# A change to a kernel

A Trainium2 kernel in raw Bass. Each change is traced through the code before it is run; then its result is given, and at the end why.

## The inputs

From the reference program:

~~~python
kernel_name = 'mk_cond_resid_d2_seqx_r4_212a3d'
~~~

The reference program's inputs, by name, type and shape:

~~~text
x: float32 [64, 64, 512]
cond_2048: float32 [64, 512]
L0_cond_W_ih: float32 [512, 1536]
L0_cond_W_hh: float32 [512, 1536]
L0_cond_b_ih: float32 [1536]
L0_cond_b_hh: float32 [1536]
L1_cond_coupling: float32 [512, 512]
L1_cond_bias: float32 [512]
~~~

## The kernel

This version passes the check below. Parts that the changes do not touch are left out, as marked.

~~~python
from contextlib import ExitStack
import concourse.bass as bass
from concourse import mybir
P = 128
F32 = mybir.dt.float32
F16 = mybir.dt.float16
BF16 = mybir.dt.bfloat16
I32 = mybir.dt.int32
ALU = mybir.AluOpType
ACT = mybir.ActivationFunctionType
AX = mybir.AxisListType
RED_MAX = bass.bass_isa.ReduceOp.max
DT = 0.01
EPSILON = 0.08
ALPHA = 0.7
BETA = 0.8
CLAMP = 20.0
HALF = DT / 2
DRIFT = HALF * EPSILON
B_STEP = DRIFT * BETA
STAGE_DT = (HALF, HALF, DT, DT / 6)
OWN = (1.0 + HALF, HALF, DT, 1.0 / 3 + DT / 6)
B_MAX = BETA * CLAMP - ALPHA
B_MIN = -BETA * CLAMP - ALPHA
CHUNK = 4
SLOTS = 4
X_SLOTS = 12
PIECES = 2
MAG_WHH, MAG_COND, MAG_CPL = 0, 1, 2
AHEAD = 9
SIZES_AHEAD = 14
TANH_SCALE = 2.0 ** 15
def gru_rk4_kernel(nc, x_in, cond_in, wih_in, whh_in, cpl_in, bih_in, bhh_in, bias_in, out):
    T, _, _ = x_in.shape
    K = 4
    B = 64
    KB = K * B
    M3 = 12
    assert T % CHUNK == 0 and T >= 4 * CHUNK
# ... lines 40 to 45 stand in the diff
            return ctx.enter_context(nc.sbuf_tensor(name, shape, dt))
        def bank(name):
            return ctx.enter_context(nc.psum_tensor(name, [P, 512], F32))
        def sem(name):
            return ctx.enter_context(nc.semaphore(name))
        wih_hi = sb("wih_hi", [P, K, 1536], F16)
        wih_lo = sb("wih_lo", [P, K, 1536], F16)
        whh_hi = sb("whh_hi", [P, K, 1536], F16)
        whh_lo = sb("whh_lo", [P, K, 1536], F16)
        cpl_hi = sb("cpl_hi", [P, K, 512], F16)
        cpl_lo = sb("cpl_lo", [P, K, 512], F16)
        whh_raw = sb("whh_raw", [P, K * 1536])
        cpl_raw = sb("cpl_raw", [P, K * 512])
        gi = [sb(f"gi{i}", [P, M3, CHUNK, B]) for i in range(2)]
        ring = sb("ring", [P, SLOTS, KB])
        xs_raw = sb("xs_raw", [P, X_SLOTS, KB])
        xs_hi = [sb(f"xs_hi{i}", [P, CHUNK, K, B], F16) for i in range(2)]
        xs_lo = [sb(f"xs_lo{i}", [P, CHUNK, K, B], F16) for i in range(2)]
        xs_scaled = sb("xs_scaled", [P, 2, KB])
        ones = sb("ones", [P, P], BF16)
# ... lines 66 to 68 left out
        gi_unscale = sb("gi_unscale", [P, T // CHUNK])
        wih_sizes = sb("wih_sizes", [P, K], BF16)
        wih_pow2 = sb("wih_pow2", [P, 1])
        wih_scale = sb("wih_scale", [P, 1])
        bih = sb("bih", [P, M3])
        bhh = sb("bhh", [P, M3])
        gi_bias = sb("gi_bias", [P, M3])
# ... lines 76 to 78 left out
        mags = sb("mags", [P, 3])
        allmags = sb("allmags", [P, 3])
        pow2 = sb("pow2", [P, 3])
        scale = sb("scale", [P, 3])
# ... lines 83 to 89 left out
        th_hi = sb("th_hi", [P, KB], F16)
        th_lo = sb("th_lo", [P, KB], F16)
        cube = sb("cube", [P, KB])
# ... lines 93 to 95 left out
        b_state = sb("b_state", [P, KB])
# ... lines 97 to 101 left out
        e1 = sb("e1", [P, KB])
        h = sb("h", [P, KB])
        h_hi = sb("h_hi", [P, KB], F16)
        h_lo = sb("h_lo", [P, KB], F16)
        rz = sb("rz", [P, 2 * KB])
        n_in = sb("n_in", [P, KB])
        n_gate = sb("n_gate", [P, KB])
        h_minus_n = sb("h_minus_n", [P, KB])
# ... lines 110 to 115 stand in the diff
        ps_gi = [bank(f"ps_gi{i}") for i in range(PIECES)]
        ps_act = bank("ps_act")
        ps_own = bank("ps_own")
# ... lines 119 to 129 stand in the diff
        stored = [sem(f"stored{i}") for i in range(SLOTS)]
        wih_hi_ready = sem("wih_hi_ready")
        wih_lo_ready = sem("wih_lo_ready")
        mags_ready = sem("mags_ready")
        allmags_ready = sem("allmags_ready")
        consts_ready = sem("consts_ready")
        max_steps = sem("max_steps")
        whh_scaling = sem("whh_scaling")
        cpl_scaling = sem("cpl_scaling")
        whh_hi_ready = sem("whh_hi_ready")
        whh_lo_ready = sem("whh_lo_ready")
        cpl_hi_ready = sem("cpl_hi_ready")
        cpl_lo_ready = sem("cpl_lo_ready")
        gi_bias_ready = sem("gi_bias_ready")
        n_bias_ready = sem("n_bias_ready")
        xs_hi_ready = sem("xs_hi_ready")
        xs_lo_ready = sem("xs_lo_ready")
        xs_scaled_ready = sem("xs_scaled_ready")
        ones_ready = sem("ones_ready")
        x_size_ready = sem("x_size_ready")
        wih_size_ready = sem("wih_size_ready")
        size_summed = sem("size_summed")
        x_scaling = sem("x_scaling")
# ... lines 153 to 159 stand in the diff
        n_summed = sem("n_summed")
        rz_ready = sem("rz_ready")
        n_rh_ready = sem("n_rh_ready")
        n_in_ready = sem("n_in_ready")
# ... lines 164 to 182 left out
        th_hi_ready = sem("th_hi_ready")
        th_lo_ready = sem("th_lo_ready")
        sq_ready = sem("sq_ready")
        cube_ready = sem("cube_ready")
# ... lines 187 to 196 left out
        def wait(eng, s, value):
            if value > 0:
                eng.wait_ge(s, value)
        def rounds(u):
            return 16 * (u // SLOTS + 1)
        def x_slot(u):
            return (u - SLOTS) % X_SLOTS
        def x_rounds(u):
            return 16 * ((u - SLOTS) // X_SLOTS + 1)
        def sums_of(c):
            return c + 1 if c == 0 else c + 2
        def sizes_chunk(t):
            if t == 0:
# ... lines 210 to 221 stand in the diff
            return (t + AHEAD,) if t + AHEAD < T else ()
        def projects(t):
            return 1 <= t and first_piece(t) < LAST_PIECE
        def first_piece(t):
            return FIRST_PIECES + 3 * (t - 1)
# ... lines 227 to 248 stand in the diff
                if before < 2 * CHUNK:
                    sp.wait_ge(xs_lo_ready, before + 1)
                else:
                    sp.wait_ge(xs_scaled_ready, before - 2 * CHUNK + 1)
                sp.dma_start(xs_raw[:, x_slot(u), :], x_in[u, :, :]).then_inc(xs_loaded[x_slot(u)], 16)
            for u in range(SLOTS + X_SLOTS, 2 * CHUNK + X_SLOTS):
                refill_xs(u)
            def step(t):
# ... lines 257 to 259 left out
                if 1 <= t <= T - SLOTS:
                    slot = (t - 1) % SLOTS
                    sp.wait_ge(stored[slot], rounds(t - 1))
                    sp.dma_start(ring[:, slot, :], x_in[t - 1 + SLOTS, :, :]).then_inc(x_loaded[slot], 16)
                sp.wait_ge(out_ready, t + 1)
                sp.dma_start(out[t, :, :], ring[:, t % SLOTS, :]).then_inc(stored[t % SLOTS], 16)
# ... lines 266 to 270 left out
        def _(pe):
            def product(ps, cols, w_hi, w_lo, w_cols, v_hi, v_lo, done, first=0, end=None, before_lo=None):
                count = 3 * cols * K
                for n in range(first, count if end is None else end):
                    part, r = divmod(n, cols * K)
# ... lines 276 to 306 left out
            def sum_over_partitions(sums, sizes, count):
                for i in range(count):
                    mm = nc.tensor.matmul(sums, ones[:, :], sizes[:, i:i + 1], start=False, stop=(i == count - 1),
                                          skip_group_check=True)
                mm.then_inc(size_summed, 1)
            def sum_x_sizes(c, sums):
                pe.wait_ge(x_size_ready, CHUNK * (c + 1))
                sum_over_partitions(sums, x_sizes[:, CHUNK * c:CHUNK * (c + 1)], CHUNK)
            def project(first, lo, hi):
                for n in range(lo, hi):
                    i, r = divmod(n, 3 * K)
                    k, part = divmod(r, 3)
# ... lines 319 to 380 stand in the diff
                more_gates = t + 2 < T
                more_pieces = projects(t)
                first = first_piece(t)
                coupling(t, 0)
# ... lines 385 to 390 stand in the diff
                    project(first, 0, 18)
                coupling(t, 1)
                if t == 0:
                    project(M3 + 2, 0, 4 * 3 * K)
                if more_pieces:
                    project(first, 18, 36)
# ... lines 397 to 406 left out
        def _(act):
            def split_x_hi(u):
                c, half = u // CHUNK, u // CHUNK % 2
                if u < SLOTS:
                    act.wait_ge(x_loaded[u], 16)
                    src = ring[:, u, :]
                else:
                    act.wait_ge(xs_loaded[x_slot(u)], x_rounds(u))
                    src = xs_raw[:, x_slot(u), :]
                act.wait_ge(x_scaling, 4 * c + 3)
                if u >= 2 * CHUNK:
                    act.wait_ge(gi_summed, M3 * (c - 1))
                nc.scalar.activation(xs_hi[half][:, u % CHUNK, :, :].rearrange("p k b -> p (k b)"), src, ACT.Copy,
                                     scale=x_scale[:, c:c + 1]).then_inc(xs_hi_ready, 1)
                if u >= 2 * CHUNK:
                    if u >= 2 * CHUNK + 2:
                        act.wait_ge(xs_lo_ready, u - 1)
# ... lines 424 to 443 stand in the diff
                nc.scalar.activation(rz[:, :], ps_rz[:, :], ACT.Tanh, scale=half_unscale[:, 0:1]).then_inc(rz_ready, 1)
            def split_h_hi(u):
                act.wait_ge(h_ready, u + 1)
                nc.scalar.activation(h_hi[:, :], h[:, :], ACT.Copy, scale=scale[:, MAG_COND:MAG_COND + 1]).then_inc(h_hi_ready, 1)
            def gate_n(u):
                act.wait_ge(n_in_ready, u + 1)
                nc.scalar.activation(n_gate[:, :], n_in[:, :], ACT.Tanh).then_inc(n_gate_ready, 1)
            def gate_z(u):
                act.wait_ge(rz_ready, u + 1)
                wait(act, z_part_ready, u)
                nc.scalar.activation(z_gate[:, :], rz[:, KB:2 * KB], ACT.Identity, bias=half[:, 0:1],
                                     scale=0.5).then_inc(z_gate_ready, 1)
            def sum_sizes(dst, src, scratch):
                nc.scalar.activation(scratch, src, ACT.Abs, accum_out=dst).then_inc(sums_ready, 1)
            def seed_e1(u):
                act.wait_ge(e1_raw_ready, u + 1)
                nc.scalar.activation(ps_rk[0][:, 0:KB], e1_raw[:, :], ACT.Copy, scale=rk_scale[:, 0:1]).then_inc(e1_seeded, 1)
            def scale_e1(u):
                act.wait_ge(e1_raw_ready, u + 1)
                nc.scalar.activation(e1[:, :], e1_raw[:, :], ACT.Copy, scale=rk_scale[:, 0:1]).then_inc(e1_ready, 1)
            def keep_b(t):
                wait(act, b_ready, t)
                nc.scalar.activation(b_kept[:, :], b_state[:, :], ACT.Copy, scale=1.0 - B_STEP / 3).then_inc(b_kept_ready, 1)
            def tanh(t, s):
                wait(act, q_ready, 4 * t + s)
                nc.scalar.activation(th, q[:, s, :], ACT.Tanh).then_inc(th_ready, 1)
            def tanh_hi(t, s):
                act.wait_ge(th_ready, 4 * t + s + 1)
                nc.scalar.activation(th_hi[:, :], th, ACT.Copy, scale=TANH_SCALE).then_inc(th_hi_ready, 1)
            def square(t, s):
                nc.scalar.activation(sq, q[:, s, :], ACT.Square,
                                     scale=(STAGE_DT[s] / 3) ** 0.5).then_inc(sq_ready, 1)
            def split_whh_hi(k):
                nc.scalar.activation(whh_hi[:, k, :], whh_raw[:, k * 1536:(k + 1) * 1536], ACT.Copy,
                                     scale=scale[:, MAG_WHH:MAG_WHH + 1]).then_inc(whh_hi_ready, 1)
# ... lines 479 to 484 stand in the diff
            for k in range(K):
                raw = gi[k // 2][:, :, :, :].rearrange("p m j b -> p (m j b)")
                nc.scalar.activation(wih_hi[:, k, :], raw[:, k % 2 * 1536:(k % 2 + 1) * 1536], ACT.Copy,
                                     scale=wih_scale[:, 0:1]).then_inc(wih_hi_ready, 1)
# ... lines 489 to 536 stand in the diff
                more_pieces = projects(t)
                first = first_piece(t)
                if t > 0:
                    tanh(t, 0)
                    tanh_hi(t, 0)
                    square(t, 0)
                if more_cells:
                    gate_rz(t + 1)
                if more_gates:
                    seed_rz(t + 2)
                tanh(t, 1)
                tanh_hi(t, 1)
                square(t, 1)
                if more_cells:
                    gate_n(t + 1)
# ... lines 552 to 557 stand in the diff
                    store_gi(M3 + 2)
                    store_gi(M3 + 3)
                tanh(t, 2)
                tanh_hi(t, 2)
                square(t, 2)
                if more_cells:
                    split_h_hi(t + 1)
# ... lines 565 to 584 left out
        def _(dve):
            def fma(dst, a, c, b, done, op1=ALU.add):
                nc.vector.scalar_tensor_tensor(out=dst, in0=a, scalar=c, in1=b, op0=ALU.mult, op1=op1).then_inc(done, 1)
            def tt(dst, a, b, op, done):
                nc.vector.tensor_tensor(dst, a, b, op).then_inc(done, 1)
            def cell_n_rh(u):
                dve.wait_ge(n_summed, u + 1)
                dve.wait_ge(rz_ready, u + 1)
                nc.vector.scalar_tensor_tensor(out=part, in0=rz[:, 0:KB], scalar=1.0, in1=ps_n[:, 0:KB],
# ... lines 594 to 600 stand in the diff
                dve.wait_ge(h_minus_n_ready, u + 1)
                nc.vector.scalar_tensor_tensor(out=z_part[:, :], in0=rz[:, KB:2 * KB], scalar=1.0, in1=h_minus_n[:, :],
                                               op0=ALU.add, op1=ALU.mult).then_inc(z_part_ready, 1)
            def cell_h(u):
                dve.wait_ge(z_part_ready, u + 1)
                fma(h[:, :], z_part[:, :], 0.5, n_gate[:, :], h_ready)
# ... lines 607 to 612 stand in the diff
                    src = ring[:, u, :]
                else:
                    dve.wait_ge(xs_loaded[x_slot(u)], x_rounds(u))
                    src = xs_raw[:, x_slot(u), :]
                largest(x_sizes[:, u:u + 1], src, x_size_ready)
            def scale_x(c, i):
                power = x_pow2[:, c:c + 1]
                sums = ps_own[:, 0:1] if c == 1 else size_sums[:, c:c + 1]
                if i == 0:
                    dve.wait_ge(size_summed, sums_of(c))
                    nc.vector.tensor_scalar(power, sums, 2.0 ** -60, 2.0 ** -14, op0=ALU.max,
                                            op1=ALU.mult).then_inc(x_scaling, 1)
                elif i == 1:
                    dve.wait_ge(x_scaling, 4 * c + 1)
                    nc.vector.tensor_scalar(power.bitcast(I32), power.bitcast(I32), 0x7F800000, None,
                                            op0=ALU.bitwise_and).then_inc(x_scaling, 1)
                elif i == 2:
                    dve.wait_ge(x_scaling, 4 * c + 2)
                    nc.vector.reciprocal(x_scale[:, c:c + 1], power).then_inc(x_scaling, 1)
                else:
                    dve.wait_ge(wih_scaling, 2)
                    nc.vector.tensor_tensor(gi_unscale[:, c:c + 1], power, wih_pow2[:, :], ALU.mult).then_inc(x_scaling, 1)
            def split_x_lo(u):
                c, half = u // CHUNK, u // CHUNK % 2
                dve.wait_ge(xs_hi_ready, u + 1)
                src = ring[:, u, :] if u < SLOTS else xs_raw[:, x_slot(u), :]
                fma(xs_lo[half][:, u % CHUNK, :, :].rearrange("p k b -> p (k b)"), src, x_scale[:, c:c + 1],
                    xs_hi[half][:, u % CHUNK, :, :].rearrange("p k b -> p (k b)"), xs_lo_ready, ALU.subtract)
            def largest(dst, src, done):
                nc.vector.tensor_reduce(dst, src, AX.X, ALU.max, apply_absolute_value=True).then_inc(done, 1)
            def powers(lo, hi, done):
                nc.vector.tensor_scalar(pow2[:, lo:hi].bitcast(I32), mags[:, lo:hi].bitcast(I32), 0x7F800000, None,
                                        op0=ALU.bitwise_and).then_inc(done, 1)
                dve.wait_ge(done, 3 if hi - lo > 1 else 2)
                nc.vector.tensor_scalar(pow2[:, lo:hi], pow2[:, lo:hi], 2.0 ** -14, None, op0=ALU.mult).then_inc(done, 1)
                dve.wait_ge(done, 4 if hi - lo > 1 else 3)
                nc.vector.reciprocal(scale[:, lo:hi], pow2[:, lo:hi]).then_inc(done, 1)
# ... lines 650 to 670 stand in the diff
            dve.wait_ge(wih_scaling, 1)
            nc.vector.tensor_scalar(wih_pow2[:, :].bitcast(I32), wih_pow2[:, :].bitcast(I32), 0x7F800000, None,
# ... lines 673 to 695 stand in the diff
            nc.vector.tensor_scalar(mags[:, MAG_COND:MAG_COND + 1], allmags[:, MAG_COND:MAG_COND + 1], 1.0, None,
                                    op0=ALU.max).then_inc(whh_scaling, 1)
            dve.wait_ge(whh_scaling, 2)
            powers(MAG_WHH, MAG_COND + 1, whh_scaling)
            dve.wait_ge(whh_scaling, 5)
            nc.vector.tensor_tensor(gh_scale[:, :], scale[:, MAG_WHH:MAG_WHH + 1], scale[:, MAG_COND:MAG_COND + 1],
                                    ALU.mult).then_inc(whh_scaling, 1)
            nc.vector.tensor_tensor(half_unscale[:, :], pow2[:, MAG_WHH:MAG_WHH + 1], pow2[:, MAG_COND:MAG_COND + 1],
# ... lines 704 to 727 stand in the diff
            dve.wait_ge(cpl_scaling, 1)
            powers(MAG_CPL, MAG_CPL + 1, cpl_scaling)
            dve.wait_ge(cpl_scaling, 4)
            nc.vector.tensor_scalar(rk_scale[:, :], scale[:, MAG_CPL:MAG_CPL + 1], TANH_SCALE, None,
                                    op0=ALU.mult).then_inc(cpl_scaling, 1)
            for s in range(4):
                nc.vector.tensor_scalar(rk_unscale[:, s:s + 1], pow2[:, MAG_CPL:MAG_CPL + 1], STAGE_DT[s] / TANH_SCALE, None,
                                        op0=ALU.mult).then_inc(cpl_scaling, 1)
            dve.wait_ge(cpl_scaling, 5)
# ... lines 737 to 756 stand in the diff
                    tt(base[:, :], q[:, 0, :], part, ALU.subtract, base_ready)
                else:
                    dve.wait_ge(q_sum_ready, t + 1)
                    fma(base[:, :], q_sum[:, :], 1.0 / 3, part, base_ready, ALU.subtract)
            def stage_q(t, s):
                dve.wait_ge(rk_summed, 4 * t + s + 1)
                if s == 0:
                    dve.wait_ge(cube_ready, 4 * t + 1)
# ... lines 765 to 807 left out
            def end_q_sum(t):
                dve.wait_ge(q_step_ready, t + 1)
                dve.wait_ge(q_ready, 4 * t + 2)
                fma(q_sum[:, :], q[:, 2, :], 2.0, q_step[:, :], q_sum_ready)
            def end_b(t):
                dve.wait_ge(b_sum_ready, 3 * t + 3)
                dve.wait_ge(q_ready, 4 * t + 3)
                fma(b_raw[:, :], q[:, 3, :], B_STEP / 3, y_b, b_raw_ready)
# ... lines 816 to 845 stand in the diff
                    stage_y(t, 0)
                seed_e(t, 1)
                sum_b(t, 0)
                if t > 0:
                    split_tanh_lo(t, 0)
                    stage_cube(t, 0)
                if more_cells and t > 0:
                    cell_n_rh(t + 1)
                stage_b(t, 0)
                stage_q(t, 0)
# ... lines 856 to 861 stand in the diff
                if t > 0:
                    stage_y(t, 1)
                    seed_e(t, 2)
                split_tanh_lo(t, 1)
                stage_cube(t, 1)
# ... lines 867 to 908 left out
            def split_x_lo(u):
                pool.wait_ge(xs_hi_ready, u + 1)
                pool.wait_ge(xs_scaled_ready, u - 2 * CHUNK + 1)
                half = u // CHUNK % 2
                subtract(xs_lo[half][:, u % CHUNK, :, :].rearrange("p k b -> p (k b)"), xs_scaled[:, u % 2, :],
                         xs_hi[half][:, u % CHUNK, :, :].rearrange("p k b -> p (k b)"), xs_lo_ready)
# ... lines 915 to 964 left out
def kernel(x, cond_2048, L0_cond_W_ih, L0_cond_W_hh, L0_cond_b_ih, L0_cond_b_hh, L1_cond_coupling, L1_cond_bias):
# ... lines 966 to 970 left out
    NB, T, D = x.shape
    K = D // 128
# ... lines 973 to 991 left out
~~~

## The check

Each version is built for the chip and then run in the instruction-level simulator with its race detector on. The run must end, and the outputs must be finite and agree with the reference within bounds. A version can fail by a data race, a semaphore race, a deadlock, NaN or inf, wrong values, a read of memory that it has not written, or a refusal by the build. The simulator fills memory that was never written with NaN and refuses most reads of bytes that still belong to an earlier tile. The race detector takes semaphore waits and drains, with what follows from them, as order. Queue order serves between TensorE's matmuls and transposes, except in the row-tile case below; on another engine it does not order a compute instruction's write after an earlier compute instruction's read, whatever the distance. It also counts as data races, when nothing orders them, two engines on one PSUM bank and 32-partition quadrant, reads included; two matmuls from different row tiles of one tiling mode into one bank and quadrant; and two Pool instructions in which different Q7 cores both read or both write the same 16 partitions, the cores being counted from each operand's start partition. A wait on an engine's compute instruction covers its earlier compute instructions. Most reads of SBUF or PSUM bytes last written under another tensor's name are refused, padding included.

## Change 1, to the kernel above

~~~diff
--- before.py
+++ after.py
@@ -40,6 +40,7 @@
     assert M3 == 3 * CHUNK
     LAST_PIECE = T // CHUNK * M3
     FIRST_PIECES = M3 + 6
+    BY_DVE = 4
     ctx = ExitStack()
     with ctx:
         def sb(name, shape, dt=F32):
@@ -110,6 +111,7 @@
         z_part = sb("z_part", [P, KB])
         z_gate = sb("z_gate", [P, KB])
         half = sb("half", [P, 1])
+        zeros = xs_lo[1][:, 0:2, :, :].rearrange("p j k b -> p (j k b)")
         ps_rk = [bank(f"ps_rk{i}") for i in range(2)]
         ps_rz = bank("ps_rz")
         ps_n = bank("ps_n")
@@ -119,11 +121,15 @@
         th, sq = ps_act[:, 0:KB], ps_act[:, KB:2 * KB]
         y_b, part = ps_own[:, 0:KB], ps_own[:, KB:2 * KB]
         size_sums = ps_rk[1][:, 300:300 + T // CHUNK + 1]
-        start_banks = [ps_n, ps_act] + ps_gi + ps_rk
+        half_rz = [ps_rz[:, 0:KB], ps_rz[:, KB:2 * KB]]
+        start_places = [ps_rk[0][:, 0:KB], ps_rk[1][:, 0:KB], ps_gi[0][:, 0:KB], ps_gi[1][:, 0:KB]] + half_rz + [ps_n[:, 0:KB]]
+        start_places = start_places + start_places[0:4] + start_places[0:1]
+        FIRST_ROUND = 7
         wih_loaded = [sem(f"wih_loaded{k}") for k in range(K)]
         whh_loaded = [sem(f"whh_loaded{k}") for k in range(K)]
         cpl_loaded = sem("cpl_loaded")
         cond_loaded = sem("cond_loaded")
+        h_loaded = sem("h_loaded")
         bias_loaded = sem("bias_loaded")
         x_loaded = [sem(f"x_loaded{i}") for i in range(SLOTS)]
         xs_loaded = [sem(f"xs_loaded{i}") for i in range(X_SLOTS)]
@@ -153,7 +159,8 @@
         wih_scaling = sem("wih_scaling")
         gi_summed = sem("gi_summed")
         gi_ready = sem("gi_ready")
-        rz_marked = sem("rz_marked")
+        gi_first_ready = sem("gi_first_ready")
+        zeros_ready = sem("zeros_ready")
         rz_seeded = sem("rz_seeded")
         n_seeded = sem("n_seeded")
         rz_summed = sem("rz_summed")
@@ -210,12 +217,10 @@
                 return 2
             c, rest = divmod(t + 10, CHUNK)
             return c if rest == 0 and c < T // CHUNK else None
-        def piece_bank(g):
-            if g < M3:
-                return start_banks[g % len(start_banks)], max(0, g - len(start_banks) + 1)
-            if g < M3 + PIECES:
-                return ps_gi[g % PIECES], g - 3
-            return ps_gi[g % PIECES], g - PIECES + 1
+        def piece_place(g):
+            return start_places[g] if g < M3 else ps_gi[g % PIECES][:, 0:KB]
+        def stored_pieces(n):
+            return n - BY_DVE
         def splits_x(t):
             if t < 3:
                 return ((), (8, 9), (10, 11))[t]
@@ -227,22 +232,20 @@
         block = ctx.enter_context(nc.Block())
         @block.sync
         def _(sp):
+            sp.dma_start(q[:, 0, :], cond_in).then_inc(cond_loaded, 16)
             for u in range(SLOTS):
                 sp.dma_start(ring[:, u, :], x_in[u, :, :]).then_inc(x_loaded[u], 16)
             for k in range(K):
                 raw = gi[k // 2][:, :, :, :].rearrange("p m j b -> p (m j b)")
                 sp.dma_start(raw[:, k % 2 * 1536:(k % 2 + 1) * 1536], wih_in[:, k, :]).then_inc(wih_loaded[k], 16)
-            for u in range(SLOTS, 2 * SLOTS):
-                sp.dma_start(xs_raw[:, x_slot(u), :], x_in[u, :, :]).then_inc(xs_loaded[x_slot(u)], 16)
             sp.dma_start(bih[:, :], bih_in).then_inc(bias_loaded, 16)
             sp.dma_start(bhh[:, :], bhh_in).then_inc(bias_loaded, 16)
             sp.dma_start(rk_bias[:, :], bias_in).then_inc(bias_loaded, 16)
-            sp.dma_start(q[:, 0, :], cond_in).then_inc(cond_loaded, 16)
-            sp.dma_start(h[:, :], cond_in).then_inc(cond_loaded, 16)
+            sp.dma_start(h[:, :], cond_in).then_inc(h_loaded, 16)
             for k in range(K):
                 sp.dma_start(whh_raw[:, k * 1536:(k + 1) * 1536], whh_in[:, k * 1536:(k + 1) * 1536]).then_inc(whh_loaded[k], 16)
             sp.dma_start(cpl_raw[:, :], cpl_in).then_inc(cpl_loaded, 16)
-            for u in range(2 * SLOTS, SLOTS + X_SLOTS):
+            for u in range(SLOTS, SLOTS + X_SLOTS):
                 sp.dma_start(xs_raw[:, x_slot(u), :], x_in[u, :, :]).then_inc(xs_loaded[x_slot(u)], 16)
             def refill_xs(u):
                 before = u - X_SLOTS
@@ -319,62 +322,102 @@
                     g = first + i
                     m = g % M3
                     par = g // M3 % 2
-                    ps, stored_first = piece_bank(g)
+                    ps = piece_place(g)
                     if r == 0:
-                        pe.wait_ge(gi_ready, stored_first)
+                        pe.wait_ge(gi_ready, stored_pieces(g - PIECES + 1))
                     if part == 2:
                         w, v = wih_lo, xs_hi[par]
                     else:
                         w, v = wih_hi, (xs_hi, xs_lo)[part][par]
-                    last = nc.tensor.matmul(ps[:, 0:CHUNK * B].rearrange("p (j b) -> p j b", j=CHUNK),
+                    last = nc.tensor.matmul(ps.rearrange("p (j b) -> p j b", j=CHUNK),
                                             w[:, k, m * P:(m + 1) * P], v[:, :, k, :],
                                             start=(r == 0), stop=(r == 3 * K - 1))
                     if r == 3 * K - 1:
                         last.then_inc(gi_summed, 1)
+            def keep_busy(ps, operand, count):
+                for _ in range(count):
+                    nc.tensor.matmul(ps, operand[:, 0:P], operand, start=True, stop=True)
+            pe.wait_ge(zeros_ready, 1)
+            keep_busy(ps_rz[:, :], zeros, 1)
             pe.wait_ge(ones_ready, 3)
             sum_x_sizes(0, size_sums[:, 0:1])
-            pe.wait_ge(wih_size_ready, K)
-            sum_over_partitions(size_sums[:, T // CHUNK:T // CHUNK + 1], wih_sizes[:, :], K)
-            pe.wait_ge(xs_hi_ready, CHUNK)
-            pe.wait_ge(wih_hi_ready, 1)
-            nc.tensor.matmul(ps_rz[:, :], wih_hi[:, 0, 0:P], xs_hi[0][:, 0:2, :, :].rearrange("p j k b -> p (j k b)"),
-                             start=True, stop=True).then_inc(rz_marked, 1)
-            pe.wait_ge(xs_lo_ready, CHUNK)
+            wih_sum = size_sums[:, T // CHUNK:T // CHUNK + 1]
             for k in range(K):
-                for part in range(3):
-                    if part == 0:
-                        pe.wait_ge(wih_hi_ready, k + 1)
-                    if part == 2:
-                        pe.wait_ge(wih_lo_ready, k + 1)
-                    w, v = (wih_lo if part == 2 else wih_hi), (xs_lo[0] if part == 1 else xs_hi[0])
-                    for m, ps in enumerate(start_banks):
-                        last = nc.tensor.matmul(ps[:, 0:CHUNK * B].rearrange("p (j b) -> p j b", j=CHUNK),
+                pe.wait_ge(wih_size_ready, k + 1)
+                mm = nc.tensor.matmul(wih_sum, ones[:, :], wih_sizes[:, k:k + 1], start=False, stop=(k == K - 1),
+                                      skip_group_check=True)
+                if k == K - 1:
+                    mm.then_inc(size_summed, 1)
+                keep_busy(ps_gi[0][:, :], zeros, 6)
+            def first_round(k, part):
+                if part == 0:
+                    pe.wait_ge(wih_hi_ready, k + 1)
+                if part == 2:
+                    pe.wait_ge(wih_lo_ready, k + 1)
+                w, v = (wih_lo if part == 2 else wih_hi), (xs_lo[0] if part == 1 else xs_hi[0])
+                for m in range(FIRST_ROUND):
+                    in_rz = 4 <= m < 6
+                    last = nc.tensor.matmul(start_places[m].rearrange("p (j b) -> p j b", j=CHUNK),
+                                            w[:, k, m * P:(m + 1) * P], v[:, :, k, :],
+                                            start=(k == 0 and part == 0 and not in_rz), stop=(k == K - 1 and part == 2),
+                                            skip_group_check=in_rz)
+                    if k == K - 1 and part == 2:
+                        last.then_inc(gi_summed, 1)
+            def second_round(m):
+                for k in range(K):
+                    for part in range(3):
+                        w, v = (wih_lo if part == 2 else wih_hi), (xs_lo[0] if part == 1 else xs_hi[0])
+                        last = nc.tensor.matmul(start_places[m].rearrange("p (j b) -> p j b", j=CHUNK),
                                                 w[:, k, m * P:(m + 1) * P], v[:, :, k, :],
                                                 start=(k == 0 and part == 0), stop=(k == K - 1 and part == 2))
-                        if k == K - 1 and part == 2:
-                            last.then_inc(gi_summed, 1)
-            project(len(start_banks), 0, (M3 - len(start_banks)) * 3 * K)
+                last.then_inc(gi_summed, 1)
+            def first_gates(k, w, v, last):
+                for m in range(M3):
+                    ps, col = (ps_rz, m) if m < 2 * K else (ps_n, m - 2 * K)
+                    mm = nc.tensor.matmul(ps[:, col * B:(col + 1) * B], w[:, k, m * P:(m + 1) * P],
+                                          v[:, k * B:(k + 1) * B], start=False, stop=last, skip_group_check=True)
+                    if last and m in (2 * K - 1, M3 - 1):
+                        mm.then_inc(rz_summed if m < 2 * K else n_summed, 1)
+            pe.wait_ge(xs_hi_ready, CHUNK)
+            first_round(0, 0)
+            pe.wait_ge(xs_lo_ready, CHUNK)
+            first_round(0, 1)
+            first_round(1, 0)
+            first_round(1, 1)
+            first_round(0, 2)
+            first_round(2, 0)
+            first_round(2, 1)
+            first_round(1, 2)
+            first_round(3, 0)
+            first_round(3, 1)
+            first_round(2, 2)
+            first_round(3, 2)
+            pe.wait_ge(gi_first_ready, 1)
+            second_round(7)
+            pe.wait_ge(gi_first_ready, 2)
+            second_round(8)
+            pe.wait_ge(gi_ready, 1)
+            second_round(9)
+            pe.wait_ge(gi_ready, 2)
+            second_round(10)
             sum_x_sizes(1, ps_own[:, 0:1])
+            pe.wait_ge(gi_ready, 6)
+            second_round(11)
             pe.wait_ge(h_hi_ready, 1)
             pe.wait_ge(h_lo_ready, 1)
             pe.wait_ge(rz_seeded, 1)
             pe.wait_ge(n_seeded, 1)
-            for part, w, v in ((0, whh_hi, h_hi), (1, whh_hi, h_lo), (2, whh_lo, h_hi)):
-                for k in range(K):
-                    if part == 0:
-                        pe.wait_ge(whh_hi_ready, k + 1)
-                    if part == 2:
-                        pe.wait_ge(whh_lo_ready, k + 1)
-                    for m in range(M3):
-                        ps, col = (ps_rz, m) if m < 2 * K else (ps_n, m - 2 * K)
-                        last = nc.tensor.matmul(ps[:, col * B:(col + 1) * B], w[:, k, m * P:(m + 1) * P],
-                                                v[:, k * B:(k + 1) * B], start=False,
-                                                stop=(part == 2 and k == K - 1), skip_group_check=True)
-                        if part == 2 and k == K - 1 and m in (2 * K - 1, M3 - 1):
-                            last.then_inc(rz_summed if m < 2 * K else n_summed, 1)
-            pe.wait_ge(xs_hi_ready, 2 * CHUNK)
-            pe.wait_ge(xs_lo_ready, 2 * CHUNK)
-            project(M3, 0, 2 * 3 * K)
+            for k in range(K):
+                pe.wait_ge(whh_hi_ready, k + 1)
+                first_gates(k, whh_hi, h_hi, False)
+                first_gates(k, whh_hi, h_lo, False)
+                if k > 0:
+                    pe.wait_ge(whh_lo_ready, k)
+                    first_gates(k - 1, whh_lo, h_hi, False)
+            pe.wait_ge(whh_lo_ready, K)
+            first_gates(K - 1, whh_lo, h_hi, True)
+            pe.wait_ge(gi_ready, 7)
+            keep_busy(ps_gi[0][:, :], whh_hi[:, 0, 0:512], 16)
             gates_rz(1, 0, 64)
             pe.wait_ge(cpl_lo_ready, K)
             def step(t):
@@ -385,6 +428,9 @@
                 if t == 0:
                     gates_rz(1, 64)
                     gates_n(1)
+                    pe.wait_ge(xs_hi_ready, 2 * CHUNK)
+                    pe.wait_ge(xs_lo_ready, 2 * CHUNK)
+                    project(M3, 0, 2 * 3 * K)
                 if more_pieces:
                     pe.wait_ge(xs_hi_ready, CHUNK * ((first + 2) // M3 + 1))
                     pe.wait_ge(xs_lo_ready, CHUNK * ((first + 2) // M3 + 1))
@@ -424,20 +470,24 @@
                     nc.scalar.activation(xs_scaled[:, u % 2, :], src, ACT.Copy,
                                          scale=x_scale[:, c:c + 1]).then_inc(xs_scaled_ready, 1)
             def store_gi(g):
-                act.wait_ge(gi_summed, g + 1)
+                act.wait_ge(gi_summed, 6 if g == 4 else g + 1)
                 m = g % M3
                 act.wait_ge(x_scaling, 4 * (g // M3) + 4)
                 nc.scalar.activation(gi[g // M3 % 2][:, m, :, :].rearrange("p j b -> p (j b)"),
-                                     piece_bank(g)[0][:, 0:CHUNK * B], ACT.Identity,
+                                     piece_place(g), ACT.Identity,
                                      bias=gi_bias[:, m:m + 1], scale=gi_unscale[:, g // M3:g // M3 + 1]).then_inc(gi_ready, 1)
             def seed_rz(u):
-                act.wait_ge(gi_ready, M3 * (u // CHUNK) + 2 * K)
-                act.wait_ge(rz_ready, u) if not (u == 0) else act.wait_ge(rz_marked, 1)
+                if u < CHUNK:
+                    act.wait_ge(gi_ready, 6)
+                    act.wait_ge(gi_first_ready, 2)
+                else:
+                    act.wait_ge(gi_ready, stored_pieces(M3 * (u // CHUNK) + 2 * K))
+                wait(act, rz_ready, u)
                 nc.scalar.activation(ps_rz[:, :].rearrange("p (m b) -> p m b", b=B),
                                      gi[u // CHUNK % 2][:, 0:2 * K, u % CHUNK, :], ACT.Copy,
                                      scale=gh_scale[:, 0:1]).then_inc(rz_seeded, 1)
             def seed_n(u):
-                act.wait_ge(n_rh_ready, u) if u else act.wait_ge(gi_ready, 7)
+                act.wait_ge(n_rh_ready, u) if u else act.wait_ge(gi_ready, 5)
                 nc.scalar.activation(ps_n[:, 0:KB], n_bias[:, :], ACT.Copy).then_inc(n_seeded, 1)
             def gate_rz(u):
                 act.wait_ge(rz_summed, u + 1)
@@ -479,6 +529,10 @@
             def split_cpl_hi(k):
                 nc.scalar.activation(cpl_hi[:, k, :], cpl_raw[:, k * 512:(k + 1) * 512], ACT.Copy,
                                      scale=scale[:, MAG_CPL:MAG_CPL + 1]).then_inc(cpl_hi_ready, 1)
+            act.wait_ge(cond_loaded, 16)
+            tanh(0, 0)
+            tanh_hi(0, 0)
+            square(0, 0)
             for u in range(CHUNK):
                 split_x_hi(u)
             act.wait_ge(wih_scaling, 3)
@@ -489,48 +543,41 @@
             for k in range(2, K):
                 act.wait_ge(whh_loaded[k], 16)
                 sum_sizes(whh_mags[:, k:k + 1], whh_raw[:, k * 1536:(k + 1) * 1536], whh_lo[:, k, :])
+            act.wait_ge(cpl_loaded, 16)
+            sum_sizes(mags[:, MAG_CPL:MAG_CPL + 1], cpl_raw[:, :], cpl_lo[:, :, :].rearrange("p k n -> p (k n)"))
             act.wait_ge(gi_bias_ready, 2)
             act.wait_ge(wih_lo_ready, K)
-            for g in range(8):
-                store_gi(g)
-            act.wait_ge(cond_loaded, 32)
-            act.wait_ge(gi_ready, 8)
-            tanh(0, 0)
-            tanh_hi(0, 0)
-            square(0, 0)
-            store_gi(8)
+            store_gi(2)
+            store_gi(3)
             act.wait_ge(whh_scaling, 8)
             split_whh_hi(0)
             split_whh_hi(1)
+            for g in range(4, 8):
+                store_gi(g)
             seed_rz(0)
             act.wait_ge(n_bias_ready, 1)
             seed_n(0)
             split_whh_hi(2)
             split_whh_hi(3)
+            store_gi(9)
+            store_gi(10)
             for u in range(CHUNK, 2 * CHUNK):
                 split_x_hi(u)
-            store_gi(9)
-            act.wait_ge(cpl_loaded, 16)
-            sum_sizes(mags[:, MAG_CPL:MAG_CPL + 1], cpl_raw[:, :], cpl_lo[:, :, :].rearrange("p k n -> p (k n)"))
-            store_gi(10)
-            store_gi(11)
             act.wait_ge(consts_ready, 2)
             act.wait_ge(half_ready, 1)
-            keep_b(0)
+            gate_rz(0)
+            seed_rz(1)
             act.wait_ge(cpl_scaling, 4)
             split_cpl_hi(0)
+            gate_n(0)
+            seed_n(1)
             split_cpl_hi(1)
-            gate_rz(0)
             split_cpl_hi(2)
-            gate_n(0)
-            store_gi(12)
-            seed_rz(1)
+            split_h_hi(0)
             split_cpl_hi(3)
-            seed_n(1)
-            split_h_hi(0)
+            keep_b(0)
             seed_e1(0)
             scale_e1(0)
-            store_gi(13)
             def step(t):
                 more_cells = t + 1 < T
                 more_gates = t + 2 < T
@@ -552,6 +599,9 @@
                     gate_z(t + 1)
                 if more_pieces:
                     store_gi(first)
+                if t == 0:
+                    store_gi(M3)
+                    store_gi(M3 + 1)
                 if more_gates:
                     seed_n(t + 2)
                 if t == 0:
@@ -594,7 +644,9 @@
                                                op0=ALU.add, op1=ALU.mult).then_inc(n_rh_ready, 1)
             def cell_n_in(u):
                 dve.wait_ge(n_rh_ready, u + 1)
-                dve.wait_ge(gi_ready, M3 * (u // CHUNK + 1))
+                dve.wait_ge(gi_ready, stored_pieces(M3 * (u // CHUNK + 1)))
+                if u == 0:
+                    dve.wait_ge(gi_first_ready, BY_DVE)
                 fma(n_in[:, :].rearrange("p (m b) -> p m b", b=B), part.rearrange("p (m b) -> p m b", b=B),
                     half_unscale[:, 0:1], gi[u // CHUNK % 2][:, 8:12, u % CHUNK, :], n_in_ready)
             def cell_z(u):
@@ -607,6 +659,16 @@
             def split_h_lo(u):
                 dve.wait_ge(h_hi_ready, u + 2)
                 fma(h_lo[:, :], h[:, :], scale[:, MAG_COND:MAG_COND + 1], h_hi[:, :], h_lo_ready, ALU.subtract)
+            def split_tanh_lo(t, s):
+                dve.wait_ge(th_hi_ready, 4 * t + s + 1)
+                dve.wait_ge(sq_ready, 4 * t + s + 1)
+                fma(th_lo[:, :], th, TANH_SCALE, th_hi[:, :], th_lo_ready, ALU.subtract)
+            def stage_cube(t, s):
+                dve.wait_ge(sq_ready, 4 * t + s + 1)
+                if s == 1:
+                    dve.wait_ge(n_in_ready, min(t + 2, T))
+                nc.vector.scalar_tensor_tensor(out=cube[:, :] if s == 0 else part, in0=sq, scalar=-OWN[s], in1=q[:, s, :],
+                                               op0=ALU.add, op1=ALU.mult).then_inc(cube_ready, 1)
             def size_x(u):
                 if u < SLOTS:
                     dve.wait_ge(x_loaded[u], 16)
@@ -650,21 +712,50 @@
             def size_whh(k):
                 dve.wait_ge(whh_loaded[k], 16)
                 largest(whh_mags[:, k:k + 1], whh_raw[:, k * 1536:(k + 1) * 1536], max_steps)
+            nc.vector.memset(zeros, 0.0).then_inc(zeros_ready, 1)
             nc.vector.memset(ones[:, :], 1.0).then_inc(ones_ready, 1)
             nc.vector.memset(size_sums, 0.0).then_inc(ones_ready, 1)
             nc.vector.memset(ps_own[:, 0:1], 0.0).then_inc(ones_ready, 1)
             nc.vector.memset(half[:, :], 0.5).then_inc(half_ready, 1)
+            dve.wait_ge(cond_loaded, 16)
+            largest(mags[:, MAG_COND:MAG_COND + 1], q[:, 0, :], max_steps)
+            nc.vector.tensor_scalar(b_state[:, :], q[:, 0, :], BETA, -ALPHA, op0=ALU.mult, op1=ALU.add).then_inc(consts_ready, 1)
             for u in range(CHUNK):
                 size_x(u)
             for i in range(3):
                 scale_x(0, i)
-            for k in range(K):
+            def size_wih(k):
                 dve.wait_ge(wih_loaded[k], 16)
                 raw = gi[k // 2][:, :, :, :].rearrange("p m j b -> p (m j b)")
                 largest(wih_sizes[:, k:k + 1], raw[:, k % 2 * 1536:(k % 2 + 1) * 1536], wih_size_ready)
-                if k < 2:
-                    split_x_lo(2 * k)
-                    split_x_lo(2 * k + 1)
+            def split_wih_lo(k):
+                dve.wait_ge(wih_hi_ready, k + 1)
+                raw = gi[k // 2][:, :, :, :].rearrange("p m j b -> p (m j b)")
+                fma(wih_lo[:, k, :], raw[:, k % 2 * 1536:(k % 2 + 1) * 1536], wih_scale[:, 0:1], wih_hi[:, k, :],
+                    wih_lo_ready, ALU.subtract)
+            def split_whh_lo(k):
+                dve.wait_ge(whh_hi_ready, k + 1)
+                fma(whh_lo[:, k, :], whh_raw[:, k * 1536:(k + 1) * 1536], scale[:, MAG_WHH:MAG_WHH + 1], whh_hi[:, k, :],
+                    whh_lo_ready, ALU.subtract)
+            def split_cpl_lo(k):
+                dve.wait_ge(cpl_hi_ready, k + 1)
+                fma(cpl_lo[:, k, :], cpl_raw[:, k * 512:(k + 1) * 512], scale[:, MAG_CPL:MAG_CPL + 1], cpl_hi[:, k, :],
+                    cpl_lo_ready, ALU.subtract)
+            def store_first(g):
+                dve.wait_ge(gi_summed, g + 1)
+                dve.wait_ge(gi_bias_ready, 2)
+                dve.wait_ge(wih_lo_ready, K)
+                dve.wait_ge(x_scaling, 4)
+                nc.vector.tensor_scalar(gi[0][:, g, :, :].rearrange("p j b -> p (j b)"), piece_place(g), gi_unscale[:, 0:1],
+                                        gi_bias[:, g:g + 1], op0=ALU.mult, op1=ALU.add).then_inc(gi_first_ready, 1)
+            split_tanh_lo(0, 0)
+            stage_cube(0, 0)
+            size_wih(0)
+            split_x_lo(0)
+            split_x_lo(1)
+            size_wih(1)
+            size_wih(2)
+            size_wih(3)
             dve.wait_ge(size_summed, 2)
             nc.vector.tensor_scalar(wih_pow2[:, :], size_sums[:, T // CHUNK:T // CHUNK + 1], 2.0 ** -60, 2.0 ** -14, op0=ALU.max,
                                     op1=ALU.mult).then_inc(wih_scaling, 1)
@@ -673,23 +764,23 @@
                                     op0=ALU.bitwise_and).then_inc(wih_scaling, 1)
             dve.wait_ge(wih_scaling, 2)
             nc.vector.reciprocal(wih_scale[:, :], wih_pow2[:, :]).then_inc(wih_scaling, 1)
+            split_x_lo(2)
+            split_x_lo(3)
             scale_x(0, 3)
+            size_whh(0)
+            dve.wait_ge(wih_scaling, 3)
+            split_wih_lo(0)
             dve.wait_ge(bias_loaded, 48)
             nc.vector.tensor_tensor(gi_bias[:, 0:8], bih[:, 0:8], bhh[:, 0:8], ALU.add).then_inc(gi_bias_ready, 1)
             nc.vector.tensor_copy(gi_bias[:, 8:12], bih[:, 8:12]).then_inc(gi_bias_ready, 1)
             nc.vector.tensor_scalar(rk_bias[:, :], rk_bias[:, :], -ALPHA / BETA, None, op0=ALU.add).then_inc(consts_ready, 1)
-            dve.wait_ge(cond_loaded, 32)
-            largest(mags[:, MAG_COND:MAG_COND + 1], q[:, 0, :], max_steps)
-            size_whh(0)
-            for k in range(K):
-                dve.wait_ge(wih_hi_ready, k + 1)
-                raw = gi[k // 2][:, :, :, :].rearrange("p m j b -> p (m j b)")
-                fma(wih_lo[:, k, :], raw[:, k % 2 * 1536:(k % 2 + 1) * 1536], wih_scale[:, 0:1], wih_hi[:, k, :],
-                    wih_lo_ready, ALU.subtract)
             size_whh(1)
+            split_wih_lo(1)
+            split_wih_lo(2)
             dve.wait_ge(max_steps, 3)
             dve.wait_ge(sums_ready, 2)
             largest(mags[:, MAG_WHH:MAG_WHH + 1], whh_mags[:, :], mags_ready)
+            split_wih_lo(3)
             dve.wait_ge(allmags_ready, 1)
             nc.vector.tensor_scalar(mags[:, MAG_WHH:MAG_WHH + 1], allmags[:, MAG_WHH:MAG_WHH + 1], 2.0 ** -60, None,
                                     op0=ALU.max).then_inc(whh_scaling, 1)
@@ -704,24 +795,24 @@
                                     ALU.mult).then_inc(whh_scaling, 1)
             dve.wait_ge(whh_scaling, 7)
             nc.vector.tensor_scalar(half_unscale[:, :], half_unscale[:, :], 0.5, None, op0=ALU.mult).then_inc(whh_scaling, 1)
+            store_first(0)
+            store_first(1)
+            dve.wait_ge(h_loaded, 16)
             nc.vector.tensor_scalar(h_hi[:, :], h[:, :], scale[:, MAG_COND:MAG_COND + 1], None, op0=ALU.mult).then_inc(h_hi_ready, 1)
             nc.vector.tensor_scalar(n_bias[:, :].rearrange("p (m b) -> p m b", b=B),
                                     bhh[:, 8:12].unsqueeze(2).broadcast_to([P, K, B]), gh_scale[:, 0:1], None,
                                     op0=ALU.mult).then_inc(n_bias_ready, 1)
             split_h_lo(-1)
-            def split_whh_lo(k):
-                dve.wait_ge(whh_hi_ready, k + 1)
-                fma(whh_lo[:, k, :], whh_raw[:, k * 1536:(k + 1) * 1536], scale[:, MAG_WHH:MAG_WHH + 1], whh_hi[:, k, :],
-                    whh_lo_ready, ALU.subtract)
-            nc.vector.tensor_scalar(b_state[:, :], q[:, 0, :], BETA, -ALPHA, op0=ALU.mult, op1=ALU.add).then_inc(consts_ready, 1)
+            split_whh_lo(0)
             for u in range(CHUNK, 2 * CHUNK):
                 size_x(u)
-            for k in range(K):
-                split_whh_lo(k)
+            split_whh_lo(1)
+            store_first(8)
+            split_whh_lo(2)
             for i in range(4):
                 scale_x(1, i)
-            for u in range(CHUNK, 2 * CHUNK):
-                split_x_lo(u)
+            split_whh_lo(3)
+            store_first(11)
             dve.wait_ge(allmags_ready, 2)
             nc.vector.tensor_scalar(mags[:, MAG_CPL:MAG_CPL + 1], allmags[:, MAG_CPL:MAG_CPL + 1], 2.0 ** -60, None,
                                     op0=ALU.max).then_inc(cpl_scaling, 1)
@@ -737,20 +828,6 @@
             for s in range(3):
                 nc.vector.tensor_scalar(minus_y[:, s:s + 1], rk_scale[:, :], -DRIFT * (1, 1, 2)[s], None,
                                         op0=ALU.mult).then_inc(cpl_scaling, 1)
-            def split_cpl_lo(k):
-                dve.wait_ge(cpl_hi_ready, k + 1)
-                fma(cpl_lo[:, k, :], cpl_raw[:, k * 512:(k + 1) * 512], scale[:, MAG_CPL:MAG_CPL + 1], cpl_hi[:, k, :],
-                    cpl_lo_ready, ALU.subtract)
-            def split_tanh_lo(t, s):
-                dve.wait_ge(th_hi_ready, 4 * t + s + 1)
-                dve.wait_ge(sq_ready, 4 * t + s + 1)
-                fma(th_lo[:, :], th, TANH_SCALE, th_hi[:, :], th_lo_ready, ALU.subtract)
-            def stage_cube(t, s):
-                dve.wait_ge(sq_ready, 4 * t + s + 1)
-                if s == 1:
-                    dve.wait_ge(n_in_ready, min(t + 2, T))
-                nc.vector.scalar_tensor_tensor(out=cube[:, :] if s == 0 else part, in0=sq, scalar=-OWN[s], in1=q[:, s, :],
-                                               op0=ALU.add, op1=ALU.mult).then_inc(cube_ready, 1)
             def stage_base(t, s):
                 dve.wait_ge(cube_ready, 4 * t + s + 1)
                 if s < 3:
@@ -816,30 +893,27 @@
             def clip_b(t):
                 dve.wait_ge(b_raw_ready, t + 1)
                 nc.vector.tensor_scalar(b_state[:, :], b_raw[:, :], B_MIN, B_MAX, op0=ALU.max, op1=ALU.min).then_inc(b_ready, 1)
-            split_tanh_lo(0, 0)
-            stage_cube(0, 0)
             stage_y(0, 0)
-            split_cpl_lo(0)
             cell_n_rh(0)
             cell_n_in(0)
-            split_cpl_lo(1)
+            split_cpl_lo(0)
             dve.wait_ge(n_gate_ready, 1)
             tt(h_minus_n[:, :], h[:, :], n_gate[:, :], ALU.subtract, h_minus_n_ready)
             cell_z(0)
             cell_h(0)
-            split_cpl_lo(2)
-            dve.wait_ge(x_loaded[0], 16)
-            dve.wait_ge(xs_lo_ready, 1)
+            split_cpl_lo(1)
             dve.wait_ge(h_ready, 1)
             tt(ring[:, 0, :], ring[:, 0, :], h[:, :], ALU.add, x1_ready)
             split_h_lo(0)
             dve.wait_ge(x1_ready, 1)
+            dve.wait_ge(consts_ready, 2)
             tt(drive[:, :].rearrange("p (k b) -> p k b", b=B), ring[:, 0, :].rearrange("p (k b) -> p k b", b=B),
                rk_bias[:, :].unsqueeze(2).broadcast_to([P, K, B]), ALU.add, drive_ready)
             start_e(0)
+            split_cpl_lo(2)
             split_cpl_lo(3)
-            for u in range(2 * CHUNK, SIZES_AHEAD):
-                size_x(u)
+            for u in range(CHUNK, 2 * CHUNK):
+                split_x_lo(u)
             def step(t):
                 more_cells = t + 1 < T
                 if t > 0:
@@ -856,6 +930,8 @@
                 if t == 0:
                     stage_y(0, 1)
                     seed_e(0, 2)
+                    for u in range(2 * CHUNK, SIZES_AHEAD):
+                        size_x(u)
                     cell_n_rh(1)
                 if more_cells:
                     cell_n_in(t + 1)
~~~

### Trace

1. Hunks in order:
- `BY_DVE = 4`.
- `zeros`: a view of `xs_lo[1][:, 0:2]`, 512 fp16.
- `start_places`: pieces 0..11 go to rk0, rk1, gi0, gi1, rz low, rz high, ps_n, rk0, rk1, gi0, gi1, rk0. New semaphores `h_loaded`, `gi_first_ready`, `zeros_ready`; `rz_marked` is removed.
- `piece_place`, `stored_pieces(n) = n - 4`.
- SP: `q` loads first, `h` gets its own semaphore, `xs_raw` 4..15 load last.
- PE: `keep_busy`, `first_round`, `second_round`, `first_gates`; `project(M3, ...)` moves into step 0.
- ACT: new waits in `store_gi`, `seed_rz`, `seed_n`; prologue reordered; stores 12 and 13 move into step 0.
- DVE: `store_first` for pieces 0, 1, 8, 11; `memset(zeros)`; reordering; two waits before the `ring[:, 0]` add removed.

2. Counts. ACT stores pieces 2, 3, 4, 5, 6, 7, 9, 10, giving `gi_ready` 1..8. DVE stores 0, 1, 8, 11, giving `gi_first_ready` 1..4. Piece g ≥ 12 gives g − 3. `project` waits `stored_pieces(g - 1)` = g − 5, which is the store of piece g − 2 for g ≥ 14. For g = 12 the value 7 is piece 9 (gi0); for g = 13 the value 8 is piece 10 (gi1). `cell_n_in(0)` waits 8 and `gi_first_ready` 4, all twelve pieces. `cell_n_in(4)` waits 20, piece 23. `seed_rz(4)` waits 16, piece 19. Each count matches its piece.

3. Can a second-round matmul overwrite an unread bank? Piece 7 (rk0) waits `gi_first_ready` 1, piece 8 (rk1) waits 2, piece 9 waits `gi_ready` 1 (piece 2, gi0), piece 10 waits 2 (piece 3, gi1), piece 11 waits 6 (piece 7, rk0). All five are closed by their own wait.

4. `ps_rz` written-bits. `keep_busy(ps_rz[:, :], zeros, 1)` writes zeros over 512 columns with `start=True`; the Trainium skill, PSUM — Partial Sum Buffer, states that such a matmul clears the bank's bits and sets them on the columns it writes. Pieces 4 and 5 then add with `start=False` onto zero, and no later `start=True` hits this bank, so `first_gates` adds onto the seed. `store_gi(4)` waits `gi_summed` 6, so both halves are finished. `seed_rz(0)` waits `gi_ready` 6, covering its engine's reads of pieces 4 and 5, and needs pieces 0..7 only. `seed_n(0)` waits 5, piece 6 in `ps_n[:, 0:KB]`, whose bits that group set. Operands are fp16, 128 and 512 columns, output one bank: legal.

5. `size_sums` lives in bank rk1, columns 300 up. Piece 1 with `start=True` clears that bank's bits, not data; later sums add to or overwrite memset zero, equal either way. Does a DVE read collide with PE? The read behind `size_summed` 2 increments `wih_scaling` 1, which leads to `wih_hi_ready` 1, waited in `first_round(0, 0)`. The earlier read `scale_x(0, 0)` of rk1 against the first `wih_sum` matmul: that matmul waits `wih_size_ready` 1, from `size_wih(0)`, a later DVE instruction, which covers it. The memsets precede `ones_ready` 3. Ordered throughout.

6. `zeros` is written by the memset under the name `xs_lo1` before `zeros_ready` 1. Its overwrite by DVE `split_x_lo(4)` and `(5)` follows `store_first(11)`, which waited `gi_summed` 12, past every `keep_busy` that reads it.

7. `gi` holds raw `wih`. `store_first` waits `wih_lo_ready` 4, which follows `wih_hi_ready` 4, so both readers are done. ACT waits `wih_lo_ready` K before `store_gi(2)`; that increment follows `wih_hi_ready` 4, covering its own reads.

8. Early `tanh(0, 0)` writes `th` in `ps_act` after `cond_loaded` 16, now a single DMA. `split_tanh_lo(0, 0)` waits `th_hi_ready` 1 and `sq_ready` 1, so ACT has left the bank. `ps_act` is no longer a start bank. `keep_b(0)` follows `consts_ready` 2: `b_state` first, `rk_bias` second, both on DVE.

9. Late `keep_busy(ps_gi[0], whh_hi...)` waits `gi_ready` 7, the read of piece 9, and `whh_hi_ready` was waited in the gate loop. The next ACT read of gi0 is piece 12 behind `gi_summed` 13.

10. rk0 and rk1 reuse. `seed_e1(0)` on ACT writes `ps_rk[0][:, 0:KB]`; its last reader is DVE `store_first(11)`. The wait `e1_raw_ready` 1 presumably comes from `start_e(0)`, later on DVE; that body is left out. ACT `store_gi(7)` read rk0 before PE's `gi_ready` 6 wait, which leads there too. For rk1, `store_first(8)` is covered by `cell_n_in(0)`'s wait for `gi_first_ready` 4 for all later DVE writes; `stage_y`, `seed_e` and `coupling` are left out. `ps_own[:, 0:1]` is read by `scale_x(1, 0)`; `stage_y(0, 0)` follows the wait `x_scaling` 5.

11. Removed waits: `x_loaded[0]` and `xs_lo_ready` 1 before the in-place add on `ring[:, 0]`. Is that write ordered after `split_x_lo(0)` reads it? PE waited `xs_lo_ready` 4 and `xs_hi_ready` 4 before producing `gi_summed`, which DVE waited in `store_first(0)`. The chain also includes the load.

12. Deadlock in the prologue? ACT's `cpl` sum now gives `sums_ready` 3 before the stores; DVE's wait for 2 still names the two `whh` sums. `mags_ready` follows `max_steps` 3: cond, whh 0, whh 1. ACT: stores 2, 3, `whh_scaling` 8 (DVE reaches it without PE's second round), whh_hi 0, 1. DVE `store_first(0, 1)` need `gi_summed` 2. Piece 7 completes, ACT stores 4..7, `seed_n(0)` gets `n_bias_ready`, issued before any blocking wait. DVE `size_x(4..7)` frees `sum_x_sizes(1)`; `store_first(8)` needs `gi_summed` 9; `scale_x(1)` needs `size_summed` 3, after piece 10; `store_first(11)` needs `gi_ready` 6. ACT `split_x_hi(4)` needs `x_scaling` 7, reached after `split_whh_lo(2)`, whose hi half is already issued. `cpl_lo_ready` 4 needs `split_cpl_hi(3)`, after `split_h_hi(0)`, whose `h_ready` 1 DVE gives before `split_cpl_lo(1)`. No cycle appears.

13. Step 0. PE: `coupling(0, 0)`, gates, then waits `xs_lo_ready` 8, given before DVE's step 0. DVE `size_x(8..13)` needs `xs_raw` loads from the first batch, without waits. SP `refill_xs(16)` waits `xs_lo_ready` 5, which precedes step 0. ACT `gate_rz(1)` and `seed_rz(2)` need only chunk 0. Stores run 12, 13, 14, 15 in order, since `more_pieces` is false at t = 0, and `project(14, ...)` waits 9, 10, 11 and 12. ACT's `store_gi(M3)` follows `gate_n(1)`, which needs `cell_n_in(1)`, reachable after `stage_q(0, 0)`. `xs_lo_ready` order against Pool: `split_x_lo(8)` runs at t = 1 or beside it, after `xs_hi_ready` 9, which ACT gives after waiting `gi_summed` 12 only. Whether DVE's increments 5..8 precede it: ACT reaches that point after `store_gi(12)`, which waited `gi_summed` 13, behind PE's wait `xs_lo_ready` 8. The exact place of `splits_x` is left out; `splits_x(0)` is empty, so it lies in step 1 or later, after that store.

14. No printed line yields a certain fault. The riskiest new accesses are the shared `ps_rz` bank, closed by `gi_summed, 6 if g == 4`, and rk0's reuse by `seed_e1(0)`, whose closing increment is unseen but issued later on DVE. The forecast is a pass, with a residual chance of a data race in the omitted stage code.

Verdict before the run: it passes the check (chance of passing: 66 in 100).

### Result

The version passed the check. It also gave the right result on a Trainium2 chip.

## Why change 1 passed

A near version failed with a data race:

~~~text
PsumBankConflict: PSUM bank conflict (core 0): Activation READ(ps_rz) and the earlier PE WRITE(ps_rz) both use PSUM bank 2, partitions 0-31, and nothing orders them: the earlier instruction is PE instruction #116 and engine Activation is only synchronized with PE instructions through #115.
Prior Instruction I-564 :  PE Matmult out=[dt.float32@ps_rz_set+256:[[512, 128], [1, 256]]] in=[dt.float16@xs_hi0_set+192:[[1024, 128], [256, 4], [1, 64]], dt.float16@wih_lo_set+5248:[[6144, 128], [1, 128]]] start_tensor_calc=False stop_tensor_calc=True tile_size=(128, 128) tile_position=(0, 0)  update:S[gi_summed]++1
[cut]
~~~

From that version to this one:

~~~diff
--- before.py
+++ after.py
@@ -471,5 +471,5 @@
                                          scale=x_scale[:, c:c + 1]).then_inc(xs_scaled_ready, 1)
             def store_gi(g):
-                act.wait_ge(gi_summed, g + 1)
+                act.wait_ge(gi_summed, 6 if g == 4 else g + 1)
                 m = g % M3
                 act.wait_ge(x_scaling, 4 * (g // M3) + 4)
~~~

The weak place is `ps_rz`. `half_rz` puts pieces 4 and 5 into columns 0..255 and 256..511 of one bank, and `first_round(3, 2)` finishes them back to back, raising `gi_summed` to 5 and then 6. The Trainium skill, PSUM — Partial Sum Buffer, gives the rule: two engines on one bank and quadrant collide even at disjoint columns, so the guard goes by bank, not by address. `act.wait_ge(gi_summed, 6 if g == 4 else g + 1)` holds ScalarE's read of piece 4 until piece 5 is finished.

The near version waited `g + 1`, which is 5. Its message names I-564: output `ps_rz_set+256` is piece 5, `xs_hi0_set+192` is k = 3, and `wih_lo_set+5248` is 3·1536 + 5·128. Counting matmuls gives 1 + 4 + 28 + 77 = 110 before the last round, so piece 4 ends at #115 and piece 5 at #116, as printed. The reader is `store_gi(4)`: ScalarE is synchronized through #115 only between its waits for `gi_summed` 5 and 6, and that store is its one read there. Before the change `g + 1` sufficed, because each of the six `start_banks` held one piece at a time.

By that page, such an overlap on trn2 can raise `PSUM_COLLISION` and corrupt the read; no chip run of the near version is shown (not run).

The trace in hindsight. Step 4 decided it, and step 14 named the closing wait.

Step 12, "issued before any blocking wait", is false: the `n_bias` write follows waits for `gi_summed` 2 and `h_loaded` 16; neither depends on `seed_n(0)`.

Step 13, "`gi_summed` 12 only", is false: `split_x_hi(8)` also waits `xs_loaded` and `x_scaling` 11.

Step 4's "no later `start=True`" rested on the left-out body of `product`; step 10 on `start_e`, `stage_y`, `seed_e` and `coupling`; step 12 on Pool's `allmags_ready`; step 13 on where `splits_x` is called. The pass settles the doubt over the reuse of `ps_rk[0]` and `ps_rk[1]` for the race detector, and the chip run gave right values.

To carry over. When a change packs two matmul results into different columns of one PSUM bank on the same partitions, check that the wait before the first read names the count of the last matmul into that bank, not the count of the piece being read, unless the later matmuls wait for that read.
